# Two normalised attention layers with residuals, in split half precision

A Trainium2 kernel in raw Bass, and a series of changes to it. Each change is traced through the code, then its result is given.

For each of eight batch entries the kernel runs an eight-head attention layer, handled as four pairs of heads, and then a single-head attention layer, each after a group norm and with a residual. Operands are split into fp16 high and low halves, so the tensor queue rebuilds a product from several fp16 matmuls accumulated in PSUM. Scores pass through a row maximum, `ACT.Exp`, a rescale, a split, a transpose and the product with V, spread as unit steps over the tensor, scalar, vector and Pool queues. Meanwhile projection groups pass through `proj` and `stg`, and the sync queue moves weights, `stacks` and V by DMA. Counting semaphores order the queues, and the first steps of the next pair or batch run ahead at the end of the current one.

## The inputs

The reference program's inputs, by name, type and shape:

~~~text
x: float32 [8, 512, 32, 32]
L0_conv_norm_w: float32 [512]
L0_conv_norm_b: float32 [512]
L0_conv_qkv_w: float32 [1536, 512]
L0_conv_qkv_b: float32 [1536]
L0_conv_proj_w: float32 [512, 512]
L0_conv_proj_b: float32 [512]
L1_conv_gn_gamma: float32 [512]
L1_conv_gn_beta: float32 [512]
L1_conv_q_w: float32 [512, 512]
L1_conv_q_b: float32 [512]
L1_conv_k_w: float32 [512, 512]
L1_conv_k_b: float32 [512]
L1_conv_v_w: float32 [512, 512]
L1_conv_v_b: float32 [512]
L1_conv_proj_w: float32 [512, 512]
L1_conv_proj_b: float32 [512]
~~~

## The kernel

This version passes the check below. Parts that the changes do not touch are left out, as marked.

~~~python
from contextlib import ExitStack
import numpy as np
import concourse.bass as bass
from concourse import mybir
F32 = mybir.dt.float32
F16 = mybir.dt.float16
ALU = mybir.AluOpType
ACT = mybir.ActivationFunctionType
AX = mybir.AxisListType
ABSMAX = bass.bass_isa.ReduceOp.max
P = 128
B, C, T = 8, 512, 1024
CT = C // P
TT = T // P
HALF = 512
HEADS = 8
CH = C // HEADS
PAIRS = HEADS // 2
GROUP = C // 32
EPS0, EPS1 = 1e-5, 1e-6
WSC = 512.0
ZSC = 64.0
QSC = 1.0 / (WSC * ZSC * 2)
PSC = 4096.0
UNITS_PAIR = 2 * TT
UNITS0 = PAIRS * UNITS_PAIR
UNITS = UNITS0 + TT
QUARTERS = TT // 2
PV_PAIR = QUARTERS
PV0 = PAIRS * PV_PAIR
PVS = PV0 + 2 * QUARTERS
FILL = 6
G_PROJ0 = (PAIRS - 1) * FILL
G_PROJ1 = G_PROJ0 + CT
G_G = G_PROJ1 + CT
G_U = G_G + 2 * CT
G_NEXT = G_U + TT
GROUPS = G_NEXT + FILL
SPLITS = GROUPS - 2 * CT
STACK_INC = 4 * 16
V_INC = W_INC = 2 * 16
LAG0 = 3
PV_LAG = UNITS_PAIR // QUARTERS + LAG0
STEPS0 = UNITS_PAIR + PV_LAG + 1
AHEAD = 7
SLOTS = 4
def spread_chunks(first_step, per_step):
    steps, n = {}, 0
    for st, k in enumerate(per_step, first_step):
        steps[st] = [divmod(n + i, 4) for i in range(k)]
        n += k
    return steps
FILL_CHUNKS = spread_chunks(AHEAD, (2,) * 8 + (2, 2, 1, 1, 1, 1))
PROJ_CHUNKS = spread_chunks(17, (2, 2, 2, 2, 2, 3, 3))
NEXT_CHUNKS = spread_chunks(4, (4,) * FILL)
NEXT_AHEAD = {9: (0, 1), 10: (2,), 11: (3, 4, 5, 6)}
STEPS1 = TT + 4
def finished(chunks, st):
    return [j for j, i in chunks.get(st, ()) if i == 3]
def group_count(b, m):
    return b * GROUPS + (FILL + m + 1)
def split_count(b, m):
    return b * SPLITS + (FILL + (m if m < G_PROJ0 else m - 2 * CT) + 1)
def unit_count(b, n):
    return b * UNITS + (n + 1)
def staged_pv(b, v):
    return b * PVS + (v + 2)
def used_pv(b, v):
    return b * PVS + (v + 3)
def pair_unit(u):
    return (u % 4) // 2, 2 * (u // 4) + u % 2
def build(nc, x, w, y, consts, scratch, scratch_b):
    ctx = ExitStack()
    with ctx:
        def sb(name, cols, dt=F32):
            return ctx.enter_context(nc.sbuf_tensor(name, [P, cols], dt))
        def sem(name):
            return ctx.enter_context(nc.semaphore(name))
        def f16(ap):
            return ap.bitcast(F16)
        xin = sb("xin", CT * T)
        r2 = sb("x1_att", 2 * CT * T)
        r1 = sb("probs_t", 8192)
        r3 = sb("stacks_probs", 8192)
        z0buf = sb("z0", CT * T)
        natbuf = sb("nat", 3072)
        globuf = sb("g_lo", 2048)
        stgbuf = sb("staging", 2 * HALF)
        pvsbuf = sb("pv_staging", 2 * HALF)
        zstbuf = sb("z_staging", 2 * T)
        wcurbuf = sb("wqkv_pair", 1538)
        wp0 = sb("wp0", 2 * CT * C, F16)
        wm1 = sb("wm1", 2 * CT * C, F16)
        wu1 = sb("wu1", 2 * CT * C, F16)
        cst = sb("ident_gavg", 2 * P)
        ident16 = sb("ident16", P, F16)
        vec = sb("vectors", 64)
        small = sb("small", 160)
        xin_v = xin[:, :].rearrange("p (c t) -> p c t", c=CT)
        x1 = r2[:, 0:CT * T].rearrange("p (c t) -> p c t", c=CT)
        att = f16(r2[:, CT * T:]).rearrange("p (s c t) -> p s c t", s=2, c=CT)
        z1 = att
        z0 = f16(z0buf[:, :]).rearrange("p (s c t) -> p s c t", s=2, c=CT)
        probs_t = f16(r1[:, :]).rearrange("p (k h s j t) -> p k h s j t", k=2, h=2, s=2, j=TT)
        u_t = [f16(r1[:, 4096 * s + 2048:4096 * s + 4096]).rearrange("p (j o) -> p j o", j=TT) for s in range(2)]
        stacks = f16(r3[:, 0:3072]).rearrange("p (s h t) -> p s h t", s=3, h=2)
        v_cur = f16(r3[:, 3072:4096]).rearrange("p (s j c) -> p s j c", s=2, j=TT)
        probs32 = [r3[:, 4096:5120], r3[:, 5120:6144], zstbuf[:, 0:T], zstbuf[:, T:2 * T]]
        probs_hi = [f16(r3[:, 6144:6656]), f16(r3[:, 6656:7168]), f16(globuf[:, 0:512]), f16(globuf[:, 512:1024])]
        probs_lo = [f16(r3[:, 7168:7680]), f16(r3[:, 7680:8192]), f16(globuf[:, 1024:1536]), f16(globuf[:, 1536:2048])]
        g_s = [f16(r3[:, 0:2048]).rearrange("p (c t) -> p c t", c=CT),
               f16(globuf[:, :]).rearrange("p (c t) -> p c t", c=CT)]
        qk_nat = f16(natbuf[:, 0:2048]).rearrange("p (n s t) -> p n s t", n=2, s=2)
        v_nat = f16(natbuf[:, 2048:3072]).rearrange("p (s j c) -> p s j c", s=2, j=TT)
        stg = stgbuf[:, :].rearrange("p (k t) -> p k t", k=2)
# ... lines 116 to 157 left out
        scores = ctx.enter_context(nc.psum_tensor("scores", [P, 2, 2, HALF], F32))
        trans = ctx.enter_context(nc.psum_tensor("transposed", [P, 2, T], F16))
        pv = ctx.enter_context(nc.psum_tensor("pv", [P, HALF], F32))
        proj = ctx.enter_context(nc.psum_tensor("proj", [P, HALF], F32))
# ... lines 162 to 168 left out
        with nc.Block() as block:
            @block.sync
            def _(sp):
                for dst, name in ((wq1, "q1"), (wk1, "k1"), (wv1, "v1"), (wp1t, "p1_t")):
                    sp.dma_start(dst, w[name].rearrange("(j p) c -> p j c", p=P)).then_inc(loaded1, 16)
                sp.dma_start(vec[:, 0:44], w["vectors"]).then_inc(loadedv, 16)
                sp.dma_start(cst[:, :], consts).then_inc(loadedv, 16)
                sp.dma_start(gain_row, w["gain1"].rearrange("(a n) -> a n", a=1).broadcast_to([P, C])).then_inc(loadedv, 16)
                for dst, name in ((w0t, "qkv_t"), (wp0t, "p0_t")):
                    sp.dma_start(dst, w[name].rearrange("(j p) c -> p j c", p=P)).then_inc(loaded0, 16)
                sp.wait_ge(w0_split, 1)
                for s in range(2):
# ... lines 181 to 187 left out
            def _(pool):
                nc.gpsimd.memset(neg_half, -0.5).then_inc(pvs_used, 2)
                pool.wait_ge(tops_in, 1)
                nc.gpsimd.partition_all_reduce(tops, tmp[:, 0:4], P, ABSMAX).then_inc(tops_out, 1)
# ... lines 192 to 232 left out
            def _(act):
                banks = [scores[:, k // 2, k % 2, :] for k in range(4)]
                for n, d in enumerate([raw[:, c, :] for raw in (m_raw, u_raw) for c in range(CT)]):
                    act.wait_ge(bank_filled, n + 1)
                    nc.scalar.activation(d, banks[n % 4], ACT.Copy).then_inc(bank_read, 1)
                act.wait_ge(loadedv, 3 * 16)
                nc.scalar.activation(ident16[:, :], ident, ACT.Copy).then_inc(pvs_full, 1)
# ... lines 240 to 242 left out
                def step(ins):
                    nonlocal chain
                    chain += 1
                    ins.then_inc(setup_chain, 1)
                    dve.wait_ge(setup_chain, chain)
# ... lines 248 to 291 left out
                    step(v.tensor_scalar(raw, raw, inv[:, k + 1:k + 2], None, ALU.mult))
                    step(v.tensor_copy(pair[:, 0], raw))
                    step(v.tensor_tensor(pair[:, 1], raw, pair[:, 0], ALU.subtract))
        x_loaded, y_stored = sem("x_loaded"), sem("y_stored")
        w_loaded = sem("w_loaded")
        stack_a, stack_b, v_moved = sem("stack_a"), sem("stack_b"), sem("v_moved")
        scores_done, neg_max_done, bias_done = sem("scores_done"), sem("neg_max_done"), sem("bias_done")
        exp_done, sum_scaled, inv_done = sem("exp_done"), sem("sum_scaled"), sem("inv_done")
        rescaled, rescaled_odd = sem("rescaled"), sem("rescaled_odd")
        hi_done, lo_done = sem("hi_done"), sem("lo_done")
        trans_hi, trans_lo = sem("trans_hi"), sem("trans_lo")
        kept_hi, kept_lo = sem("kept_hi"), sem("kept_lo")
        pv_done, pvs_hi = sem("pv_done"), sem("pvs_hi")
        group_done, stg_full, stg_hi, stg_used = sem("group_done"), sem("stg_full"), sem("stg_hi"), sem("stg_used")
        gn_in, gn_out, gn_chain = sem("gn_in"), sem("gn_out"), sem("gn_chain")
        pow_in, pow_out, z_coef = sem("pow_in"), sem("pow_out"), sem("z_coef")
        z32_done, z_hi, z_done0, z_done1 = sem("z32_done"), sem("z_hi"), sem("z_done0"), sem("z_done1")
        GN_CHAIN = 10
        def per_batch(eng, body):
            with eng.Fori(0, B - 1) as b:
                body(b, False)
            body(B - 1, True)
        def per_pair(eng, b, body):
            with eng.Fori(0, PAIRS - 1) as p:
                body(p, False)
            body(PAIRS - 1, True)
        def probs_t_of(u, s):
            head, tile = pair_unit(u)
            return probs_t[:, (u // 4) % 2, head, s, :, (tile % 2) * P:(tile % 2) * P + P]
        def free_within(v0):
            def free(u):
                return v0 + u // 4 - 1 if u % 4 == 0 and u >= 8 else None
            return free
        def free_across(v0):
            return lambda u: v0 - 1 if u == 0 else None
        def free_next_batch(v0):
            return lambda u: v0 if u == 2 else v0 - 2 if u == 0 else None
        def free1(v0, u):
            return v0 + 2 * (u // 2 - 1) if u % 2 == 0 and u >= 4 else None
        def free_nothing(u):
            return None
        def back(u):
            return SLOTS
        def back_first(u):
            return SLOTS if u >= SLOTS else None
        def back_next_batch(u):
            return 2 if u < 2 else SLOTS
        with nc.Block() as block:
            @block.sync
            def _(sp):
                def stacks_of(head, done):
                    rows = slice(head * CH, head * CH + CH)
                    low, high = slice(0, CH), slice(CH, P)
                    for dst, src in ((stacks[low, 1:3, head], qk_nat[rows, 1, :, :]),
                                     (stacks[high, 1:3, head], qk_nat[rows, 1, :, :]),
                                     (stacks[low, 0, head], qk_nat[rows, 0, 0, :]),
                                     (stacks[high, 0, head], qk_nat[rows, 0, 1, :])):
                        sp.dma_start(dst, src).then_inc(done, 16)
                def move_v(*halves):
                    for s in halves:
                        sp.dma_start(v_cur[:, s], v_nat[:, s]).then_inc(v_moved, 16)
                def load_x(b):
                    sp.dma_start(xin_v, x[b].rearrange("(c p) t -> p c t", p=P)).then_inc(x_loaded, 16)
                def load_w(p):
                    sp.dma_start(f16(wcurbuf[:, 0:1536]), scratch[p]).then_inc(w_loaded, 16)
                    sp.dma_start(b_cur, scratch_b[p]).then_inc(w_loaded, 16)
                load_x(0)
                load_w(0)
                sp.wait_ge(stg_used, 4)
                stacks_of(0, stack_a)
                stacks_of(1, stack_b)
                sp.wait_ge(stg_used, FILL)
                move_v(0, 1)
                load_w(1)
                def batch(b, last):
                    def pair(p, last_pair):
                        bp = b * UNITS + p * UNITS_PAIR
                        if not last_pair:
                            sp.wait_ge(stg_used, b * GROUPS + p * FILL + (FILL + 4))
                            sp.wait_ge(scores_done, bp + UNITS_PAIR - 2)
                            stacks_of(0, stack_a)
                            sp.wait_ge(scores_done, bp + UNITS_PAIR)
                            stacks_of(1, stack_b)
                            sp.wait_ge(group_done, b * GROUPS + p * FILL + 2 * FILL)
                            load_w(p + 2)
                            sp.wait_ge(stg_used, b * GROUPS + p * FILL + 2 * FILL)
                            sp.wait_ge(pv_done, b * PVS + p * PV_PAIR + PV_PAIR)
                            move_v(0, 1)
                    per_pair(sp, b, pair)
                    if not last:
                        sp.wait_ge(stg_used, group_count(b, G_G - 1))
                        load_x(b + 1)
                    for q in range(QUARTERS):
                        if q == 2 and not last:
                            sp.wait_ge(stg_used, group_count(b, G_NEXT + 3))
                            sp.wait_ge(scores_done, unit_count(b, UNITS - 1))
                            stacks_of(0, stack_a)
                            stacks_of(1, stack_b)
                        sp.wait_ge(pvs_used, used_pv(b, PV0 + 2 * q + 1))
                        cols = slice(256 * q, 256 * q + 256)
                        sp.dma_start(y[b].rearrange("(c p) t -> p c t", p=P)[:, :, cols], x1[:, :, cols])\
                          .then_inc(y_stored, 16)
                    if not last:
                        sp.wait_ge(stg_used, group_count(b, G_NEXT + 5))
                        load_w(1)
                        move_v(0)
                    sp.wait_ge(y_stored, (b * QUARTERS + QUARTERS) * 16)
                    if not last:
                        move_v(1)
                per_batch(sp, batch)
            @block.tensor
            def _(pe):
                THREE = ((0, 0), (0, 1), (1, 0))
                def products(out, terms, first, last):
                    for i, (lhs, rhs) in enumerate(terms):
                        for k, (a, c) in enumerate(THREE):
                            mm = nc.tensor.matmul(out, lhs(a), rhs(c), start=(first and i + k == 0),
                                                  stop=(last and i == len(terms) - 1 and k == 2))
                    return mm
                def group(out, terms):
                    return products(out, terms, True, True)
                def qkv_chunk(j, i):
                    if j < 4:
                        n, cols = (1, 0)[j // 2], slice((j % 2) * HALF, (j % 2) * HALF + HALF)
                        return products(proj[:, :], [(lambda s: w_cur[:, s, i, n, :], lambda s: z0[:, s, i, cols])],
                                        i == 0, i == 3)
                    rows = slice((4 * (j - 4) + i) * P, (4 * (j - 4) + i) * P + P)
                    return group(proj[:, i * P:i * P + P],
                                 [(lambda s, c=c: z0[:, s, c, rows], lambda s, c=c: w_cur[:, s, c, 2, :])
                                  for c in range(CT)])
                def qkv_chunks(chunks, count):
                    for j, i in chunks:
                        if i == 0:
                            pe.wait_ge(stg_full, count + j)
                        mm = qkv_chunk(j, i)
                        if i == 3:
                            mm.then_inc(group_done, 1)
                def transpose(n, slot, s, first=False):
                    ready, done, kept = ((hi_done, trans_hi, kept_hi), (lo_done, trans_lo, kept_lo))[s]
                    src = (probs_hi, probs_lo)[s]
                    if not first:
                        pe.wait_ge(kept, n - 1)
                    pe.wait_ge(ready, n)
                    for j in range(TT):
                        last = nc.tensor.transpose(trans[:, s, j * P:j * P + P], src[slot][:, j * P:j * P + P],
                                                   ident16[:, :])
                    last.then_inc(done, 1)
                def scores0(n0, st, moved, prologue=False):
                    head, tile = pair_unit(st)
                    if st in (0, 2):
                        pe.wait_ge((stack_a, stack_b)[head], moved * STACK_INC)
                    if not (prologue and st < 2):
                        pe.wait_ge(exp_done, n0 + st - 1)
                    for half in range(2):
                        cols = slice(half * HALF, half * HALF + HALF)
                        for k in range(2):
                            mm = nc.tensor.matmul(scores[:, st % 2, half, :],
                                                  stacks[:, 0, head, tile * P:tile * P + P],
                                                  stacks[:, 1 + k, head, cols], start=(k == 0), stop=(k == 1))
                    mm.then_inc(scores_done, 1)
                def unit_step(n0, st, moved, prologue=False, between=lambda: None):
                    if st < UNITS_PAIR:
                        scores0(n0, st, moved, prologue)
                    u = st - LAG0
                    if 0 <= u < UNITS_PAIR:
                        transpose(n0 + (u + 1), u % SLOTS, 0, first=prologue and u == 0)
                    between()
                    if 0 <= u < UNITS_PAIR:
                        transpose(n0 + (u + 1), u % SLOTS, 1, first=prologue and u == 0)
                def gn_sums(n):
                    for k in range(2):
                        pe.wait_ge(gn_in, 2 * n + (k + 1))
                        nc.tensor.matmul(proj[:, k * CT:k * CT + CT], gavg,
                                         gn[:, 0, :] if k == 0 else gn[:, 3, :],
                                         start=True, stop=True).then_inc(gn_out, 1)
                gn_sums(0)
                pe.wait_ge(z_done0, CT)
                pe.wait_ge(w_loaded, W_INC)
                for j in range(FILL):
                    if j:
                        pe.wait_ge(stg_full, j)
                    if j == 1:
                        pe.wait_ge(z_done1, CT)
                    for i in range(4):
                        mm = qkv_chunk(j, i)
                    mm.then_inc(group_done, 1)
                for st in range(AHEAD):
                    unit_step(0, st, 1, prologue=True)
                def batch(b, last):
                    def pair(p, last_pair):
                        n0 = b * UNITS + p * UNITS_PAIR
                        v0 = b * PVS + p * PV_PAIR
                        m0 = b * GROUPS + p * FILL + FILL
                        moved = b * PAIRS + p + 1
                        def pv_chunk(st):
                            for q in range(QUARTERS):
                                j = st - (4 * q + PV_LAG)
                                if 0 <= j < 4:
                                    if j == 0:
                                        pe.wait_ge(kept_hi, n0 + 4 * q + 4)
                                        pe.wait_ge(kept_lo, n0 + 4 * q + 4)
                                        pe.wait_ge(pvs_full, v0 + q + 1)
                                        if q == 0:
                                            pe.wait_ge(v_moved, moved * V_INC)
                                    for kt in (2 * j, 2 * j + 1):
                                        for i, (a, c) in enumerate(THREE):
                                            for head in range(2):
                                                mm = nc.tensor.matmul(
                                                    pv[head * CH:head * CH + CH, 0:256],
                                                    v_cur[:, a, kt, head * CH:head * CH + CH],
                                                    probs_t[:, q % 2, head, c, kt, :],
# ... lines 503 to 505 left out
                        def fill(st):
# ... lines 507 to 512 left out
                            for o, i in PROJ_CHUNKS.get(st, ()):
# ... lines 514 to 518 left out
                                if i == 3:
                                    mm.then_inc(group_done, 1)
                        for st in range(AHEAD, STEPS0):
                            ahead = st - (STEPS0 - AHEAD)
# ... lines 523 to 527 left out
                    def out_proj_chunk(o, half, bank, i):
                        cols = slice(half * HALF, half * HALF + HALF)
                        return products(bank[:, :], [(lambda s: wp0_v[:, s, i, o * P:o * P + P],
                                                      lambda s: att[:, s, i, cols])], i == 0, i == 3)
                    per_pair(pe, b, pair)
                    banks = (proj, pv)
                    for o in range(CT):
                        if o == 0:
                            pe.wait_ge(pvs_used, used_pv(b, PV0 - 1))
                        pe.wait_ge(stg_full, group_count(b, G_PROJ1 + o - (1 if o == 0 else 2)))
                        for i in range(4):
                            mm = out_proj_chunk(o, 1, banks[o % 2], i)
                        mm.then_inc(group_done, 1)
                    pe.wait_ge(stg_full, group_count(b, G_G - 1))
                    gn_sums(b * 2 + 1)
                    for m in range(2 * CT):
# ... lines 544 to 546 left out
                        for c in range(CT):
                            if o == 0:
                                pe.wait_ge((z_done0, z_done1)[half], (b * 2 + 1) * CT + (c + 1))
                            mm = products(banks[m % 2][:, :], [(lambda s: wm1_v[:, s, c, o * P:o * P + P],
                                                                lambda s: z1[:, s, c, cols])], c == 0, c == CT - 1)
                        mm.then_inc(group_done, 1)
                    for m in range(TT):
                        pe.wait_ge(stg_full, group_count(b, G_U + m - 2))
                        group(banks[m % 2][:, :], [(lambda s, c=c: z1[:, s, c, m * P:m * P + P],
                                                    lambda s, c=c: wu1_v[:, s, c, :]) for c in range(CT)])\
                            .then_inc(group_done, 1)
                    n0 = b * UNITS + UNITS0
                    v0 = b * PVS + PV0
                    for st in range(STEPS1):
                        if st < TT:
                            if st == 0:
                                pe.wait_ge(stg_used, group_count(b, G_U - 1))
                            pe.wait_ge(exp_done, n0 + st - 1)
                            for half in range(2):
                                cols = slice(half * HALF, half * HALF + HALF)
                                mm = group(scores[:, st % 2, half, :],
                                           [(lambda s, c=c: g_s[s][:, c, st * P:st * P + P],
                                             lambda s, c=c: z1[:, s, c, cols]) for c in range(CT)])
                            mm.then_inc(scores_done, 1)
                        if not last and st == 3:
                            pe.wait_ge(stg_full, group_count(b, G_NEXT - 1))
# ... lines 573 to 582 left out
                        for q in range(QUARTERS):
                            for k in range(2):
                                if st == 2 * q + 3 + k:
# ... lines 586 to 588 left out
                                    if q == 0 and k == 0:
                                        pe.wait_ge(stg_used, group_count(b, G_NEXT - 1))
                                    pe.wait_ge(pvs_full, v0 + 2 * q + k + 1)
                                    for i in range(2):
                                        o = 2 * k + i
# ... lines 594 to 607 left out
            def _(act):
                def exponentials(n, par, slot, layer, back):
                    act.wait_ge(bias_done, n)
                    if back is not None:
                        act.wait_ge(lo_done, n - back)
                    nc.scalar.activation(probs32[slot], scores[:, par, :, :].rearrange("p a t -> p (a t)"), ACT.Exp,
                                         bias=exp_bias[:, par:par + 1], scale=exp_scale[:, layer:layer + 1],
                                         accum_out=row_sum[:, par:par + 1]).then_inc(exp_done, 1)
                def rescale(n, par, slot):
                    act.wait_ge(inv_done, n)
                    nc.scalar.activation(probs32[slot], probs32[slot], ACT.Copy, scale=row_inv[:, par:par + 1])\
                      .then_inc(rescaled, 1)
                def keep_lo(n, dst, free):
                    act.wait_ge(trans_lo, n)
                    if free is not None:
                        act.wait_ge(pv_done, free)
                    nc.scalar.activation(dst, trans[:, 1, :].rearrange("p (j t) -> p j t", j=TT), ACT.Copy)\
                      .then_inc(kept_lo, 1)
                def unit_step(n0, st, free, back, between=lambda: None):
                    u = st - 1
                    if 0 <= u < UNITS_PAIR and u % 2 == 0:
                        rescale(n0 + (u + 1), 0, u % SLOTS)
                    if st < UNITS_PAIR:
                        exponentials(n0 + (st + 1), st % 2, st % SLOTS, 0, back(st))
                    between()
                    u = st - LAG0
                    if 0 <= u < UNITS_PAIR:
                        keep_lo(n0 + (u + 1), probs_t_of(u, 1), free(u))
                def stage(count, m, src, scale, bias, two_back=True):
                    act.wait_ge(group_done, count)
                    if two_back:
                        act.wait_ge(stg_used, count - 2)
                    if bias is None:
                        nc.scalar.activation(stg[:, m % 2, :], src, ACT.Copy, scale=scale).then_inc(stg_full, 1)
                    else:
                        nc.scalar.activation(stg[:, m % 2, :], src, ACT.Identity, scale=scale, bias=bias)\
                          .then_inc(stg_full, 1)
                def qkv_stage(count, j, two_back=True):
                    n = (1, 0)[j // 2] if j < 4 else None
                    bias = None if n is None else b_cur[:, n:n + 1]
                    stage(count, j, proj[:, :], QSC, bias, two_back)
                def normalise(src, count, first=False):
                    act.wait_ge(z_coef, count)
                    for half in range(2):
                        for c in range(CT):
                            if half == 1:
                                act.wait_ge(z_done0, (count - 1) * CT + (c + 1))
                            elif not first:
                                act.wait_ge(z_done1, (count - 2) * CT + (c + 1))
                            nc.scalar.activation(zst[:, c, :], src[:, c, half * HALF:half * HALF + HALF], ACT.Identity,
                                                 scale=gn[:, 8, c:c + 1], bias=gn[:, 9, c:c + 1]).then_inc(z32_done, 1)
# ... lines 659 to 664 left out
                def batch(b, last):
                    def pair(p, last_pair):
# ... lines 667 to 669 left out
                        def others(st):
                            for q in range(QUARTERS):
                                if st == 4 * q + PV_LAG + 3:
                                    act.wait_ge(pv_done, v0 + (q + 1))
                                    act.wait_ge(pvs_used, v0 + (q + 1))
                                    nc.scalar.activation(pvs[:, q % 2, 0:256], pv[:, 0:256], ACT.Copy, scale=1.0 / PSC)\
                                      .then_inc(pvs_full, 1)
# ... lines 677 to 702 left out
                    for st in range(STEPS1):
# ... lines 704 to 715 left out
                        for q in range(QUARTERS):
                            for k in range(2):
                                if st == 2 * q + 3 + k:
                                    act.wait_ge(pv_done, v0 + (2 * q + k + 1))
                                    act.wait_ge(pvs_used, v0 + (2 * q + k + 1))
                                    for i in range(2):
                                        o = 2 * k + i
# ... lines 723 to 735 left out
            def _(dve):
                v = nc.vector
                def row_max(n, par, layer):
                    dve.wait_ge(scores_done, n)
                    v.tensor_reduce(neg_max[:, par:par + 1], scores[:, par, :, :], AX.XY, ALU.max, negate=True)\
                     .then_inc(neg_max_done, 1)
                    dve.wait_ge(neg_max_done, n)
                    v.tensor_scalar(exp_bias[:, par:par + 1], neg_max[:, par:par + 1], exp_scale[:, layer:layer + 1],
                                    None, ALU.mult).then_inc(bias_done, 1)
                def row_inverse(n, par):
                    dve.wait_ge(exp_done, n)
                    v.tensor_scalar(row_scaled[:, par:par + 1], row_sum[:, par:par + 1], 1.0 / PSC, None, ALU.mult)\
                     .then_inc(sum_scaled, 1)
                    dve.wait_ge(sum_scaled, n)
                    v.reciprocal(row_inv[:, par:par + 1], row_scaled[:, par:par + 1]).then_inc(inv_done, 1)
                def split(n, h, par, slot, back):
                    if par == 1:
                        dve.wait_ge(inv_done, n)
                        v.tensor_scalar(probs32[slot], probs32[slot], row_inv[:, par:par + 1], None, ALU.mult)\
                         .then_inc(rescaled_odd, 1)
                        dve.wait_ge(rescaled_odd, h)
                    else:
                        dve.wait_ge(rescaled, h)
                    if back is not None:
                        dve.wait_ge(trans_hi, n - back)
                    v.tensor_copy(probs_hi[slot], probs32[slot]).then_inc(hi_done, 1)
                def keep_hi(n, dst, free):
                    dve.wait_ge(trans_hi, n)
                    if free is not None:
                        dve.wait_ge(pv_done, free)
                    v.tensor_copy(dst, trans[:, 0, :].rearrange("p (j t) -> p j t", j=TT)).then_inc(kept_hi, 1)
                def unit_step(n0, h0, st, free, back):
                    if 0 <= st - 1 < UNITS_PAIR:
                        row_inverse(n0 + st, (st - 1) % 2)
                    if st < UNITS_PAIR:
                        row_max(n0 + (st + 1), st % 2, 0)
                    if 0 <= st - 1 < UNITS_PAIR:
                        split(n0 + st, h0 + ((st - 1) // 2 + 1), (st - 1) % 2, (st - 1) % SLOTS, back(st - 1))
                    u = st - LAG0
                    if 0 <= u < UNITS_PAIR:
                        keep_hi(n0 + (u + 1), probs_t_of(u, 0), free(u))
                def group_hi(dst, m, count):
                    dve.wait_ge(stg_full, count)
                    v.tensor_copy(dst, stg[:, m % 2, :]).then_inc(stg_hi, 1)
                def qkv_hi(j, count):
                    if j < 4:
                        cols = slice((j % 2) * HALF, (j % 2) * HALF + HALF)
                        group_hi(qk_nat[:, (1, 0)[j // 2], 0, cols], j, count)
                    else:
                        group_hi(v_nat[:, 0, 4 * (j - 4):4 * (j - 4) + 4, :].rearrange("p j c -> p (j c)"), j, count)
                def stats(src, c, half):
                    v.bn_stats(gn_stats[:, c * 12 + half * 6:c * 12 + half * 6 + 6],
                               src[:, c, half * HALF:half * HALF + HALF]).then_inc(gn_chain, 1)
                def norm_coefficients(k, eps):
                    base = k * (8 + GN_CHAIN)
                    done = [8]
                    def step(ins):
                        done[0] += 1
                        ins.then_inc(gn_chain, 1)
                        dve.wait_ge(gn_chain, base + done[0])
# ... lines 796 to 818 left out
                    assert done[0] == 8 + GN_CHAIN
                def norm_split(dst, k):
                    for half in range(2):
                        cols = slice(half * HALF, half * HALF + HALF)
                        for c in range(CT):
                            n = k * 2 * CT + (half * CT + c + 1)
                            dve.wait_ge(z32_done, n)
                            v.tensor_copy(dst[:, 0, c, cols], zst[:, c, :]).then_inc(z_hi, 1)
                            if half == 0:
                                dve.wait_ge(z_hi, n)
                                v.tensor_tensor(dst[:, 1, c, cols], zst[:, c, :], dst[:, 0, c, cols], ALU.subtract)\
                                 .then_inc(z_done0, 1)
                def all_stats(src):
                    for c in range(CT):
                        for half in range(2):
                            stats(src, c, half)
# ... lines 835 to 842 left out
                def batch(b, last):
                    def pair(p, last_pair):
# ... lines 845 to 848 left out
                        for st in range(AHEAD, STEPS0):
# ... lines 850 to 856 left out
                            for q in range(QUARTERS):
                                if st == 4 * q + PV_LAG + 4:
                                    dve.wait_ge(pvs_full, v0 + (q + 2))
                                    v.tensor_copy(att[:, 0, bass.ds(p, 1), 256 * q:256 * q + 256].rearrange("p a t -> p (a t)")
                                                  if not isinstance(p, int) else att[:, 0, p, 256 * q:256 * q + 256],
                                                  pvs[:, q % 2, 0:256]).then_inc(pvs_hi, 1)
                    per_pair(dve, b, pair)
                    for half in range(2):
                        for c in range(CT):
                            dve.wait_ge(stg_used, group_count(b, (G_PROJ0, G_PROJ1)[half] + c))
                            stats(x1, c, half)
                    norm_coefficients(b * 2 + 1, EPS1)
# ... lines 869 to 902 left out
            def _(pool):
                g = nc.gpsimd
                def group_lo(lo, hi, m, count):
                    pool.wait_ge(stg_hi, count)
                    g.tensor_tensor(lo, stg[:, m % 2, :], hi, ALU.subtract).then_inc(stg_used, 1)
                def qkv_lo(j, count):
                    if j < 4:
                        n, cols = (1, 0)[j // 2], slice((j % 2) * HALF, (j % 2) * HALF + HALF)
                        group_lo(qk_nat[:, n, 1, cols], qk_nat[:, n, 0, cols], j, count)
                    else:
                        rows = slice(4 * (j - 4), 4 * (j - 4) + 4)
                        group_lo(v_nat[:, 1, rows, :].rearrange("p j c -> p (j c)"),
                                 v_nat[:, 0, rows, :].rearrange("p j c -> p (j c)"), j, count)
                def residual0(b, m, c, half):
                    pool.wait_ge(stg_full, group_count(b, m))
                    cols = slice(half * HALF, half * HALF + HALF)
                    g.tensor_tensor(x1[:, c, cols], stg[:, m % 2, :], xin_v[:, c, cols], ALU.add).then_inc(stg_used, 1)
                def rough_rsqrt(k):
                    pool.wait_ge(pow_in, k + 1)
                    g.tensor_tensor(gn[:, 5, :], gn[:, 4, :], neg_half, ALU.pow).then_inc(pow_out, 1)
                def split_lo(n, slot, back):
                    pool.wait_ge(hi_done, n)
                    if back is not None:
                        pool.wait_ge(trans_lo, n - back)
                    g.tensor_tensor(probs_lo[slot], probs32[slot], probs_hi[slot], ALU.subtract).then_inc(lo_done, 1)
                def unit_step(n0, st, back):
                    if 0 <= st - 1 < UNITS_PAIR:
                        split_lo(n0 + st, (st - 1) % SLOTS, back(st - 1))
                def norm_lo(dst, k):
                    for c in range(CT):
                        pool.wait_ge(z_hi, k * 2 * CT + (CT + c + 1))
                        g.tensor_tensor(dst[:, 1, c, HALF:T], zst[:, c, :], dst[:, 0, c, HALF:T], ALU.subtract)\
                         .then_inc(z_done1, 1)
# ... lines 936 to 996 left out
_VECTORS = ("L0_conv_norm_w", "L0_conv_norm_b", "L0_conv_qkv_b", "L0_conv_proj_b", "L1_conv_gn_gamma",
            "L1_conv_gn_beta", "L1_conv_q_b", "L1_conv_v_b", "L1_conv_proj_b")
def kernel(**inputs):
# ... lines 1000 to 1004 left out
    def by_kind(a):
        a = np.asarray(a)
        return a.reshape(HEADS, 3, CH, -1).swapaxes(0, 1).reshape(a.shape)
# ... lines 1008 to 1022 left out
    ap = {k: nc.dram_tensor(k, list(a.shape), F32, kind="ExternalInput").ap() for k, a in arrays.items()}
    y = nc.dram_tensor("y", [B, C, T], F32, kind="ExternalOutput").ap()
    scratch = nc.dram_tensor("w_pairs", [PAIRS + 1, P, 2 * CT * 3 * P], F16).ap()
    scratch_b = nc.dram_tensor("b_pairs", [PAIRS + 1, P, 2], F32).ap()
# ... lines 1027 to 1030 left out
~~~

## The check

Each version is built for the chip and then run in the instruction-level simulator with its race detector on. The run must end, and the outputs must be finite and agree with the reference within bounds. A version can fail by a data race (a PSUM bank conflict among them), a semaphore race, a deadlock, NaN or inf, wrong values, a read of memory that it has not written, or a refusal by the build. The simulator fills memory that was never written with NaN and refuses most reads of bytes that still belong to an earlier tile.

## Change 1, to the kernel above

~~~diff
--- before.py
+++ after.py
@@ -372,9 +372,8 @@
                             stacks_of(0, stack_a)
                             sp.wait_ge(scores_done, bp + UNITS_PAIR)
                             stacks_of(1, stack_b)
-                            sp.wait_ge(group_done, b * GROUPS + p * FILL + 2 * FILL)
+                            sp.wait_ge(stg_used, b * GROUPS + p * FILL + 2 * FILL)
                             load_w(p + 2)
-                            sp.wait_ge(stg_used, b * GROUPS + p * FILL + 2 * FILL)
                             sp.wait_ge(pv_done, b * PVS + p * PV_PAIR + PV_PAIR)
                             move_v(0, 1)
                     per_pair(sp, b, pair)
~~~

The sync queue now waits on `stg_used` instead of `group_done` before `load_w(p + 2)`, and the separate `stg_used` wait ahead of `move_v(0, 1)` is dropped. Two things are to be checked: whether that `stg_used` count implies every read of `w_cur` and `b_cur` for the earlier pair has finished, and whether the `stg_used` wait can be met without the weights that `load_w` brings.

For `b` 0 and `p` 0 the new wait asks `stg_used` for 12: six prologue groups and the six filled during pair 0. Pool adds one per group in `group_lo`, after `stg_hi` from the vector queue, after `stg_full` from the scalar queue, after `group_done` on the group's last matmul. Matmuls complete in program order (the Trainium skill, TensorE: Matmul & The Clock Gate), so every read of `w_cur` for those groups lies behind count 12. The reads of `b_cur` are bias operands of the activations that themselves add to `stg_full`. The count covers both buffers.

`load_w(0)` and `load_w(1)` are issued before the batch loop. They serve groups 1 to 6 and 7 to 12. Pair 0 then issues `load_w(2)`, which serves groups 13 to 18, none of them counted in the 12. Pair 1 shifts both sides by `FILL`, pair 2's `load_w(4)` serves the groups from `G_NEXT` on, which come later still, and a later batch gets its `load_w(1)` after `G_NEXT + 5`. The wait never needs the weights behind it, and `move_v(0, 1)` still stands behind the same `stg_used` count and the `pv_done` wait.

Verdict: it passes the check.

Result: the version passed the check.

## Change 2, to the kernel above

~~~diff
--- before.py
+++ after.py
@@ -325,7 +325,7 @@
         def free_across(v0):
             return lambda u: v0 - 1 if u == 0 else None
         def free_next_batch(v0):
-            return lambda u: v0 if u == 2 else v0 - 2 if u == 0 else None
+            return lambda u: v0 if u == 1 else v0 - 2 if u == 0 else None
         def free1(v0, u):
             return v0 + 2 * (u // 2 - 1) if u % 2 == 0 and u >= 4 else None
         def free_nothing(u):
@@ -438,16 +438,16 @@
                     last.then_inc(done, 1)
                 def scores0(n0, st, moved, prologue=False):
                     head, tile = pair_unit(st)
-                    if st in (0, 2):
-                        pe.wait_ge((stack_a, stack_b)[head], moved * STACK_INC)
+                    if st < 2:
+                        pe.wait_ge((stack_a, stack_b)[st], moved * STACK_INC)
                     if not (prologue and st < 2):
                         pe.wait_ge(exp_done, n0 + st - 1)
                     for half in range(2):
                         cols = slice(half * HALF, half * HALF + HALF)
                         for k in range(2):
                             mm = nc.tensor.matmul(scores[:, st % 2, half, :],
-                                                  stacks[:, 0, head, tile * P:tile * P + P],
-                                                  stacks[:, 1 + k, head, cols], start=(k == 0), stop=(k == 1))
+                                                  stacks[:, k, head, tile * P:tile * P + P],
+                                                  stacks[:, 2, head, cols], start=(k == 0), stop=(k == 1))
                     mm.then_inc(scores_done, 1)
                 def unit_step(n0, st, moved, prologue=False, between=lambda: None):
                     if st < UNITS_PAIR:
~~~

`scores0` now waits on `stack_a` and `stack_b` at steps 0 and 1 and multiplies `stacks` planes 0 and 1 by plane 2, and `free_next_batch` moves a wait to unit 1. Two things are to be checked: whether the planes `stacks_of` writes make these products sum to the scores, and whether each head's stack wait precedes its first use under `pair_unit`.

`stacks_of` puts `qk_nat[rows, 1, :, :]`, the high and low halves of K, into planes 1 and 2 on both partition halves. Plane 0 receives Q high on `low` and Q low on `high`. The matmul contracts over all 128 partitions. With `k` 0, plane 0 meets plane 2 and gives Q_hi·K_lo + Q_lo·K_lo. With `k` 1, plane 1 meets plane 2 and gives K_hi·K_lo twice. No product multiplies Q by K_hi, so the leading part of every score is absent and a K-by-K term stands in its place.

`pair_unit` gives (0, 0), (0, 1), (1, 0), (1, 1) for the first four units. Step 0 waits on `stack_a` before head 0, step 1 waits on `stack_b`, and head 1 is first read at step 2. Each wait asks for 64 per pair, which is four transfers of 16. The waits hold, and every plane read has been written.

The exponentials therefore work on Q·K_lo plus twice K_hi·K_lo, where K_lo is only the fp16 remainder of K. The attention weights and `y` are wrong.

Verdict: it gives wrong values.

Result: the version gave wrong values.

~~~text
output 0 (8, 512, 32, 32): relative error 7.360e-02 (under 2e-2 is asked for); farthest at (4, 124, 3, 4): 1.0026240348815918 for 0.49535071849823
~~~

## Change 3, to the kernel above

~~~diff
--- before.py
+++ after.py
@@ -50,10 +50,10 @@
         steps[st] = [divmod(n + i, 4) for i in range(k)]
         n += k
     return steps
-FILL_CHUNKS = spread_chunks(AHEAD, (2,) * 8 + (2, 2, 1, 1, 1, 1))
+FILL_CHUNKS = spread_chunks(AHEAD, (2, 2, 1, 2, 2, 2, 1, 2, 2, 1, 1, 1, 1, 1, 1, 2))
 PROJ_CHUNKS = spread_chunks(17, (2, 2, 2, 2, 2, 3, 3))
 NEXT_CHUNKS = spread_chunks(4, (4,) * FILL)
-NEXT_AHEAD = {9: (0, 1), 10: (2,), 11: (3, 4, 5, 6)}
+NEXT_AHEAD = {9: (0, 1), 10: (2,), 11: (3, 4, 5)}
 STEPS1 = TT + 4
 def finished(chunks, st):
     return [j for j, i in chunks.get(st, ()) if i == 3]
~~~

The projection chunks in `FILL_CHUNKS` are spread over sixteen steps instead of fourteen, and entry 11 of `NEXT_AHEAD` loses step 6. Two things are to be checked: whether the Q and K groups finish before the next pair's stacks are needed, and whether `NEXT_AHEAD` and the loop from `AHEAD` together run every unit step of a batch exactly once.

The new `FILL_CHUNKS` has sixteen entries that sum to 24, six groups of four, over steps 7 to 22, inside `range(AHEAD, STEPS0)`, which ends at 23. The running sum reaches 16 at step 15, so the four Q and K groups finish there. `ahead` is 0 at step 24 − 7 = 17, where the next pair's unit 0 first needs its stacks. The groups come two steps earlier.

`NEXT_AHEAD` now lists steps 0 to 5, while the loop starts at `AHEAD`, which is 7. Batch 0 has the prologue `range(AHEAD)`, steps 0 to 6; in batch 1 no queue runs step 6. `UNITS` is 72, so `n0` is 72 there. Steps 0 to 5 leave `exp_done` at 78 and `inv_done`, one unit behind, at 77.

At step 7 the scalar queue comes first to `rescale` of unit 6, which waits for `inv_done` 79. The vector queue comes first to `row_inverse`, which waits for `exp_done` 79. The exponentials that would post 79 stand behind that `rescale`, and the reciprocal stands behind that `exp_done` wait. Each queue waits for the other.

Verdict: it deadlocks.

Result: the version deadlocked.

~~~text
DeadlockException: Deadlock detected!
simulate(): machine quiescent with 8 timeline(s) still parked — deadlock:
  Core 0: DVE waits for ACT, ACT waits for DVE.
  The program has branches, so an instruction said to be still to come may never run.
  Core 0: DVE is stuck at I-7608 (TensorScalarPtr, kernel.py:747): exp_done (Sem124) is 78 and must be >= 79. ACT I-6281 (Activation, kernel.py:613) adds 1 on each pass of its loop, and ACT is stuck in that loop at I-6274; 71 more instructions would add to it.
  Core 0: ACT is stuck at I-6274 (Activation, kernel.py:618): inv_done (Sem126) is 77 and must be >= 79. DVE I-7610 (Reciprocal, kernel.py:750) adds 1 on each pass of its loop, and DVE is stuck in that loop at I-7608; 72 more instructions would add to it.
[cut]
~~~

## Change 4, on top of change 1

~~~diff
--- before.py
+++ after.py
@@ -37,12 +37,12 @@
 G_NEXT = G_U + TT
 GROUPS = G_NEXT + FILL
 SPLITS = GROUPS - 2 * CT
-STACK_INC = 4 * 16
+STACK_INC = 6 * 16
 V_INC = W_INC = 2 * 16
 LAG0 = 3
 PV_LAG = UNITS_PAIR // QUARTERS + LAG0
 STEPS0 = UNITS_PAIR + PV_LAG + 1
-AHEAD = 7
+AHEAD = 6
 SLOTS = 4
 def spread_chunks(first_step, per_step):
     steps, n = {}, 0
@@ -50,10 +50,10 @@
         steps[st] = [divmod(n + i, 4) for i in range(k)]
         n += k
     return steps
-FILL_CHUNKS = spread_chunks(AHEAD, (2,) * 8 + (2, 2, 1, 1, 1, 1))
+FILL_CHUNKS = spread_chunks(AHEAD, (2, 2, 1, 2, 2, 2, 1, 2, 2, 1, 1, 1, 1, 1, 1, 2))
 PROJ_CHUNKS = spread_chunks(17, (2, 2, 2, 2, 2, 3, 3))
 NEXT_CHUNKS = spread_chunks(4, (4,) * FILL)
-NEXT_AHEAD = {9: (0, 1), 10: (2,), 11: (3, 4, 5, 6)}
+NEXT_AHEAD = {9: (0, 1), 10: (2,), 11: (3, 4, 5)}
 STEPS1 = TT + 4
 def finished(chunks, st):
     return [j for j, i in chunks.get(st, ()) if i == 3]
@@ -68,7 +68,7 @@
 def used_pv(b, v):
     return b * PVS + (v + 3)
 def pair_unit(u):
-    return (u % 4) // 2, 2 * (u // 4) + u % 2
+    return u % 2, 2 * (u // 4) + (u % 4) // 2
 def build(nc, x, w, y, consts, scratch, scratch_b):
     ctx = ExitStack()
     with ctx:
@@ -325,7 +325,7 @@
         def free_across(v0):
             return lambda u: v0 - 1 if u == 0 else None
         def free_next_batch(v0):
-            return lambda u: v0 if u == 2 else v0 - 2 if u == 0 else None
+            return lambda u: v0 if u == 1 else v0 - 2 if u == 0 else None
         def free1(v0, u):
             return v0 + 2 * (u // 2 - 1) if u % 2 == 0 and u >= 4 else None
         def free_nothing(u):
@@ -342,10 +342,11 @@
                 def stacks_of(head, done):
                     rows = slice(head * CH, head * CH + CH)
                     low, high = slice(0, CH), slice(CH, P)
-                    for dst, src in ((stacks[low, 1:3, head], qk_nat[rows, 1, :, :]),
-                                     (stacks[high, 1:3, head], qk_nat[rows, 1, :, :]),
-                                     (stacks[low, 0, head], qk_nat[rows, 0, 0, :]),
-                                     (stacks[high, 0, head], qk_nat[rows, 0, 1, :])):
+                    q_hi, q_lo = qk_nat[rows, 0, 0, :], qk_nat[rows, 0, 1, :]
+                    k_hi, k_lo = qk_nat[rows, 1, 0, :], qk_nat[rows, 1, 1, :]
+                    for dst, src in ((stacks[low, 0, head], q_hi), (stacks[high, 0, head], q_lo),
+                                     (stacks[low, 2, head], k_hi), (stacks[high, 2, head], k_lo),
+                                     (stacks[low, 1, head], q_lo), (stacks[high, 1, head], q_hi)):
                         sp.dma_start(dst, src).then_inc(done, 16)
                 def move_v(*halves):
                     for s in halves:
@@ -368,7 +369,7 @@
                         bp = b * UNITS + p * UNITS_PAIR
                         if not last_pair:
                             sp.wait_ge(stg_used, b * GROUPS + p * FILL + (FILL + 4))
-                            sp.wait_ge(scores_done, bp + UNITS_PAIR - 2)
+                            sp.wait_ge(scores_done, bp + UNITS_PAIR - 1)
                             stacks_of(0, stack_a)
                             sp.wait_ge(scores_done, bp + UNITS_PAIR)
                             stacks_of(1, stack_b)
@@ -437,16 +438,16 @@
                     last.then_inc(done, 1)
                 def scores0(n0, st, moved, prologue=False):
                     head, tile = pair_unit(st)
-                    if st in (0, 2):
-                        pe.wait_ge((stack_a, stack_b)[head], moved * STACK_INC)
+                    if st < 2:
+                        pe.wait_ge((stack_a, stack_b)[st], moved * STACK_INC)
                     if not (prologue and st < 2):
                         pe.wait_ge(exp_done, n0 + st - 1)
                     for half in range(2):
                         cols = slice(half * HALF, half * HALF + HALF)
                         for k in range(2):
                             mm = nc.tensor.matmul(scores[:, st % 2, half, :],
-                                                  stacks[:, 0, head, tile * P:tile * P + P],
-                                                  stacks[:, 1 + k, head, cols], start=(k == 0), stop=(k == 1))
+                                                  stacks[:, k, head, tile * P:tile * P + P],
+                                                  stacks[:, 2, head, cols], start=(k == 0), stop=(k == 1))
                     mm.then_inc(scores_done, 1)
                 def unit_step(n0, st, moved, prologue=False, between=lambda: None):
                     if st < UNITS_PAIR:
~~~

The change interleaves the two heads, builds three `stacks` planes with six transfers per head, rearranges the score products and their waits, and shortens the lookahead to six steps with matching schedules. Two things are to be checked: whether the products over the planes give every needed Q and K term, and whether writes to head 1 of `probs_t` follow the last read of `u_t`.

Plane 0 holds Q_hi over Q_lo, plane 1 Q_lo over Q_hi, plane 2 K_hi over K_lo. Contracting 128 partitions, plane 0 with plane 2 gives Q_hi·K_hi + Q_lo·K_lo, and plane 1 with plane 2 gives Q_lo·K_hi + Q_hi·K_lo. All four terms are present. Six transfers of 16 make the 96 of `STACK_INC`. Units 0 and 1 are heads 0 and 1, matching the waits at `st < 2`. Head 0's last unit is 14, so `scores_done` at `bp + 15` releases its planes.

Head 1 of `probs_t` in slot k occupies columns 4096k + 2048 to 4096k + 4096 of `r1`, which is `u_t[k]`. Unit 1 is now the first of head 1, and `free_next_batch` asks `v0` there. A batch posts `PVS` = 24 on `pv_done`, 16 for layer 0 and 8 for layer 1, so the next batch's base `v0` covers every layer-1 product. `keep_hi` and `keep_lo` both wait for it before copying unit 1, and later head-1 units follow on the same queues.

`NEXT_AHEAD` lists steps 0 to 5 and the loop starts at 6, so each step occurs once.

Verdict: it passes the check.

Result: the version passed the check.

## Change 5, on top of change 4

~~~diff
--- before.py
+++ after.py
@@ -37,7 +37,7 @@
 G_NEXT = G_U + TT
 GROUPS = G_NEXT + FILL
 SPLITS = GROUPS - 2 * CT
-STACK_INC = 6 * 16
+STACK_INC = 4 * 16
 V_INC = W_INC = 2 * 16
 LAG0 = 3
 PV_LAG = UNITS_PAIR // QUARTERS + LAG0
~~~

`STACK_INC`, the amount per pair that the tensor queue expects on `stack_a` and `stack_b`, goes from six transfers' worth to four. Two things are to be checked: whether reaching `moved * STACK_INC` implies that all of a head's `stacks` transfers for that pair have landed, and whether those transfers finish reading `qk_nat` before the next groups overwrite it.

`stacks_of` in the version it starts from issues six transfers per head, each with `.then_inc(done, 16)`, so a pair adds 96 to each stack semaphore. With `4 * 16`, `scores0` at prologue step 0 has `moved` 1 and waits for `stack_a` at 64. The Trainium skill, DMA: Bandwidth & Descriptors, states that transfers of one issuing queue need not complete in order and that each semaphore climbs as separate engines finish. The value 64 can be met by the first four transfers, by the last four, or by shares of all six. It does not show that plane 1, written by the fifth and sixth transfers, has landed, yet the matmul with `k` 1 reads `stacks[:, 1, head]`. The wait names no single set of writers.

The same six transfers read `qk_nat`. A count of 64 leaves two transfers unaccounted for, and 128 for `moved` 2 leaves four, so these counts do not show the ends of those reads either. The groups that rewrite `qk_nat` start at step `AHEAD`, 6, after the prologue's wait on `stack_a`.

Verdict: it fails with a semaphore race.

Result: the version failed with a semaphore race.

~~~text
SemaphoreRace: PE (I-807) waits for semaphore $118 stack_a >= 64, which can be met by SP (I-415) (incremented it to 16), SP (I-416) (incremented it to 32), SP (I-417) (incremented it to 48), SP (I-418) (incremented it to 64) and also by SP (I-417) (incremented it to 48), SP (I-418) (incremented it to 64), SP (I-419) (incremented it to 80), SP (I-420) (incremented it to 96): on hardware the wait may pass after either.
~~~

## Change 6, on top of change 1

~~~diff
--- before.py
+++ after.py
@@ -37,12 +37,12 @@
 G_NEXT = G_U + TT
 GROUPS = G_NEXT + FILL
 SPLITS = GROUPS - 2 * CT
-STACK_INC = 4 * 16
+STACK_INC = 6 * 16
 V_INC = W_INC = 2 * 16
 LAG0 = 3
 PV_LAG = UNITS_PAIR // QUARTERS + LAG0
 STEPS0 = UNITS_PAIR + PV_LAG + 1
-AHEAD = 7
+AHEAD = 6
 SLOTS = 4
 def spread_chunks(first_step, per_step):
     steps, n = {}, 0
@@ -68,7 +68,7 @@
 def used_pv(b, v):
     return b * PVS + (v + 3)
 def pair_unit(u):
-    return (u % 4) // 2, 2 * (u // 4) + u % 2
+    return u % 2, 2 * (u // 4) + (u % 4) // 2
 def build(nc, x, w, y, consts, scratch, scratch_b):
     ctx = ExitStack()
     with ctx:
@@ -342,10 +342,11 @@
                 def stacks_of(head, done):
                     rows = slice(head * CH, head * CH + CH)
                     low, high = slice(0, CH), slice(CH, P)
-                    for dst, src in ((stacks[low, 1:3, head], qk_nat[rows, 1, :, :]),
-                                     (stacks[high, 1:3, head], qk_nat[rows, 1, :, :]),
-                                     (stacks[low, 0, head], qk_nat[rows, 0, 0, :]),
-                                     (stacks[high, 0, head], qk_nat[rows, 0, 1, :])):
+                    q_hi, q_lo = qk_nat[rows, 0, 0, :], qk_nat[rows, 0, 1, :]
+                    k_hi, k_lo = qk_nat[rows, 1, 0, :], qk_nat[rows, 1, 1, :]
+                    for dst, src in ((stacks[low, 0, head], q_hi), (stacks[high, 0, head], q_lo),
+                                     (stacks[low, 2, head], k_hi), (stacks[high, 2, head], k_lo),
+                                     (stacks[low, 1, head], q_lo), (stacks[high, 1, head], q_hi)):
                         sp.dma_start(dst, src).then_inc(done, 16)
                 def move_v(*halves):
                     for s in halves:
~~~

The change interleaves the heads in `pair_unit`, makes `stacks_of` write three planes with six transfers, raises `STACK_INC` to match and sets `AHEAD` to 6. Two things are to be checked: whether `NEXT_AHEAD` and the loop from `AHEAD` run each unit step exactly once, and whether the planes and stack semaphores used in `scores0` match what `stacks_of` writes for each head.

`NEXT_AHEAD` lists steps 0 to 6, and the loop `range(AHEAD, STEPS0)` now starts at 6. Batch 0 runs steps 0 to 5 in the prologue and continues from 6, once each. Batch 1 runs step 6 twice, a fault that lies a whole batch away.

The new `pair_unit` gives (0, 0), (1, 0), (0, 1), (1, 1) for units 0 to 3. `scores0` still waits `if st in (0, 2)` on `(stack_a, stack_b)[head]`. Both of those steps have head 0, so both wait on `stack_a`, and `scores0` never waits on `stack_b`. Unit 1 reads head 1 of all three planes of `stacks`, which `stacks_of(1, stack_b)` writes. In the prologue the `exp_done` wait is skipped for `st < 2` as well, so no wait of the tensor queue orders those transfers before unit 1's first matmul.

The planes disagree too: plane 1 now holds Q halves, and plane 0 times plane 1 multiplies Q by Q. That is a fault of values, which the comparison of the outputs would show. The unordered read of `stacks` by unit 1 already occurs in the first batch's prologue.

Verdict: it fails with a data race.

Result: the version failed with a data race.

~~~text
RaceCondition: Single-core race (core 0)
READ(stacks_probs) without proper synchronization with prior op WRITE(stacks_probs) that updates stack_b to 16, but this READ only waited on stack_b >= 0. The prior op is SDMA packets on HWDGE queue of SP (qSPDynamicHW) engines 0,1,2,3,4,5,6,7,8,9,10,11,12,13,14,15 (#33 on engine 0).
Prior Instruction I-421 :  SP DMACopy out=[dt.float16@stacks_probs_set+1024:[[16384, 64], [1, 1024]]] in=[dt.float16@nat_set+393216:[[6144, 64], [1, 1024]]] queue=qSPDynamicHW mode=Copy oob_is_err=True cce_op=AluOpType.bypass single_packet=False ant_dge_precooked=False  update:S[stack_b]+=16
[cut]
~~~

## Change 7, on top of change 4

~~~diff
--- before.py
+++ after.py
@@ -50,10 +50,10 @@
         steps[st] = [divmod(n + i, 4) for i in range(k)]
         n += k
     return steps
-FILL_CHUNKS = spread_chunks(AHEAD, (2, 2, 1, 2, 2, 2, 1, 2, 2, 1, 1, 1, 1, 1, 1, 2))
+FILL_CHUNKS = spread_chunks(AHEAD, (2,) * 8 + (2, 2, 1, 1, 1, 1))
 PROJ_CHUNKS = spread_chunks(17, (2, 2, 2, 2, 2, 3, 3))
 NEXT_CHUNKS = spread_chunks(4, (4,) * FILL)
-NEXT_AHEAD = {9: (0, 1), 10: (2,), 11: (3, 4, 5)}
+NEXT_AHEAD = {9: (0, 1), 10: (2,), 11: (3, 4, 5, 6)}
 STEPS1 = TT + 4
 def finished(chunks, st):
     return [j for j, i in chunks.get(st, ()) if i == 3]
~~~

`FILL_CHUNKS` returns to the fourteen-step spread and entry 11 of `NEXT_AHEAD` regains step 6, while `AHEAD` stays 6. Two things are to be checked: whether the steps in `NEXT_AHEAD` and those from `AHEAD` to `STEPS0` cover each unit step of the next batch exactly once, and whether the chunks' new timing keeps the order of `proj` and `stg` uses consistent across engines.

`NEXT_AHEAD` now lists steps 0 to 6, while the loop `range(AHEAD, STEPS0)` starts at 6. Batch 0 has the prologue `range(AHEAD)`, steps 0 to 5, and stays exact. Batch 1 has `n0` = 72 and runs step 6 twice. The first time, unit 6 fills `scores[:, 0]`, and the exponentials that read it post `exp_done` 79. The second time, `scores0` writes `scores[:, 0]` again after waiting only for `n0 + st - 1` = 77, the count of unit 4. The reading activation is two counts further on, so nothing orders it before this write. Both use the same PSUM banks and partitions. The Trainium skill, PSUM — Partial Sum Buffer, states that two engines on one bank and quadrant at once collide, and the hardware does not arbitrate.

`FILL_CHUNKS` again has fourteen entries, 24 chunks over steps 6 to 19, inside the loop's 6 to 23. `qkv_chunks` waits for `stg_full` before a group reuses `proj`, and `stage` waits for `group_done` and for `stg_used` two counts back. Those counts order `proj` and `stg` whatever the step, so that place holds; the repeated unit 6 does not.

Verdict: it fails with a data race.

Result: the version failed with a data race.

~~~text
PsumBankConflict: PSUM bank conflict (core 0): PE WRITE(scores) and the earlier Activation READ(scores) both use PSUM bank 0, partitions 0-31, and nothing orders them: the earlier instruction is Activation instruction #312 and engine PE is only synchronized with Activation instructions through #311. Two engines may not access one 2048-byte PSUM bank within the same 32-partition quadrant at the same time, reads included and whether or not their bytes overlap (here partitions 0-127 on Activation and 0-127 on PE): the bank is one single-ported RAM per partition and the hardware does not arbitrate. On trn2 the NEFF runs to completion and NRT reports TRAINIUM_NC_ERROR_TYPE_PSUM_COLLISION (NRT_EXEC_COMPLETED_WITH_ERR, code 1004), a colliding read can return corrupted data and a colliding Activation or DVE write is mostly dropped; measured for every pairing of a PE write, an Activation read or write and a DVE read or write in one block, clean across quadrants and across banks. Order the two with a semaphore wait, or put them on different banks. (neuron-cc's scheduler fences such pairs, in a pass concourse does not run; Tile serializes the accesses to each PSUM bank.)
[cut]
~~~
